# A change to a kernel

A Trainium2 kernel in raw Bass. Each change is traced through the code before it is run; then its result is given, and at the end why.

## The inputs

From the reference program:

~~~python
kernel_name = 'mk_early_fusion_d1_tok_img768_r4_32cb4b'
~~~

The reference program's inputs, by name, type and shape:

~~~text
x: float32 [64, 3, 224, 224]
txt: float32 [64, 32, 192]
L0_tok_W: float32 [192, 768]
L0_tok_b: float32 [192]
L0_tok_class_token: float32 [1, 192]
L0_tok_pos_embed: float32 [197, 192]
L0_attn_Wq: float32 [192, 768]
L0_attn_Wk: float32 [192, 768]
L0_attn_Wv: float32 [192, 384]
L0_attn_Wg: float32 [192, 384]
L0_attn_Wo: float32 [384, 192]
L0_attn_gn_weight: float32 [384]
L0_attn_gn_bias: float32 [384]
L0_ffn_gate_w: float32 [8, 192]
L0_ffn_gate_b: float32 [8]
L0_ffn_W1: float32 [8, 192, 192]
L0_ffn_B1: float32 [8, 192]
L0_ffn_W3: float32 [8, 192, 192]
L0_ffn_B3: float32 [8, 192]
L0_ffn_W2: float32 [8, 96, 192]
L0_ffn_B2: float32 [8, 192]
L0_ffn_Ws1: float32 [192, 192]
L0_ffn_Bs1: float32 [192]
L0_ffn_Ws3: float32 [192, 192]
L0_ffn_Bs3: float32 [192]
L0_ffn_Ws2: float32 [96, 192]
L0_ffn_Bs2: float32 [192]
~~~

## The kernel

This version passes the check below. Parts that the changes do not touch are left out, as marked.

~~~python
from contextlib import ExitStack
import concourse.bass as bass
from concourse import mybir
P = 128
F32 = mybir.dt.float32
F32R = mybir.dt.float32r
ALU = mybir.AluOpType
ACT = mybir.ActivationFunctionType
AX_X = mybir.AxisListType.X
IMAGES = 64
PAIRS = IMAGES // 2
D = 192
DB = D - P
PATCHES = 196
PDIM = 768
PCH = PDIM // P
TXT = 32
T = PATCHES + 1 + TXT
TT = 2 * T
SECOND = T - P
CH = 4
IMG_ROWS1 = P - TXT
H = 6
DQK = 128
DV = 64
HV = H * DV
HVC = HV // P
SC = T + (T - P)
E = 8
G = 4
I = 96
E1 = E + 1
HID = E1 * I
FC = -(-HID // P)
# ... lines 35 to 39 left out
LO_ROW = 32
W_V = 2 * H * DQK
W_G = W_V + HV
# ... lines 43 to 57 stand in the diff
    ctx = ExitStack()
    with ctx:
        def sb(name, shape, dt=F32):
            return ctx.enter_context(nc.sbuf_tensor(name, shape, dt))
        def sem(name):
            return ctx.enter_context(nc.semaphore(name))
# ... lines 64 to 70 stand in the diff
        b_13 = sb("b_13", [P, FC, 4])
        ident = sb("ident", [P, P])
        heads64 = sb("heads64", [P, P])
        rot_tab = sb("rot_tab", [P, 4, T])
        mask = sb("mask", [P, H, SC])
        sel = sb("sel", [P, FC, P], F32R)
# ... lines 77 to 89 stand in the diff
        hid2 = sb("hid2", [P, CH, D])
        outp = sb("outp", [P, CH, D])
# ... lines 92 to 95 left out
        mv2 = sb("mv2", [P, CH, 2])
        rstd2 = sb("rstd2", [P, CH])
# ... lines 98 to 107 stand in the diff
        prob = sb("prob", [P, 2, SC])
        rbn = sb("rbn", [P, 2 * HVC, 6])
        rmv = sb("rmv", [P, 2 * HVC, 2])
# ... lines 111 to 124 stand in the diff
            return qk[:, 4 * c, :]
        def gate(c):
            return qk[:, 4 * c + 1, :]
        psA = ctx.enter_context(nc.psum_tensor("psA", [P, 4, 512], F32))
        psF = ctx.enter_context(nc.psum_tensor("psF", [P, 4, 512], F32))
# ... lines 130 to 133 left out
        s_zero = sem("s_zero")
        s_set = sem("s_set")
        s_sel = sem("s_sel")
# ... lines 137 to 143 left out
        s_x1T = sem("s_x1T")
        s_x1hi = sem("s_x1hi")
# ... lines 146 to 152 left out
        s_gproj = sem("s_gproj")
# ... lines 154 to 166 left out
        s_res = sem("s_res")
        s_ln2 = sem("s_ln2")
        s_rstd2 = sem("s_rstd2")
        s_norm2 = sem("s_norm2")
        s_x2T = sem("s_x2T")
# ... lines 172 to 177 stand in the diff
        s_combhi = sem("s_combhi")
        s_comblo = sem("s_comblo")
        s_spread = sem("s_spread")
        s_weight = sem("s_weight")
        s_up = sem("s_up")
        s_up1 = sem("s_up1")
        s_prod = sem("s_prod")
# ... lines 185 to 187 left out
        s_glu = sem("s_glu")
        s_exout = sem("s_exout")
        s_down = sem("s_down")
        s_out = sem("s_out")
        s_store = sem("s_store")
        QKV = 2 * H + CH
        LN_OPS = 2 * CH + 1
        GN_OPS = 16
# ... lines 196 to 202 stand in the diff
            return not isinstance(p, int) or p > 0
        def body(steps, p):
            ahead = not isinstance(p, int) or p < PAIRS - 1
            def do(name, *args):
                if name in steps:
                    steps[name](*args)
            def ex(name, *args):
                if later(p):
                    do(name, p - 1, *args)
            def nxt(name):
# ... lines 213 to 247 stand in the diff
                    steps[name](0)
            body(steps, 0)
            body(steps, 1)
# ... lines 251 to 259 stand in the diff
        @block.sync
        def _(sp):
            n = [0]
            def const(dst, src):
                n[0] += 1
                sp.dma_start(dst, src).then_inc(s_const, 16)
            for i in range(2 * len(PIECES)):
                lo, hi = PIECES[i // 2]
# ... lines 268 to 299 left out
            def load(p):
                if later(p):
                    sp.wait_ge(s_tok, nth(1, p, -1))
                else:
                    sp.wait_ge(s_zero, 1)
                sp.dma_start(patch[:, :, 1:1 + PATCHES], a["patches"][bass.ds(p, 1), :, :, :].rearrange(
                    "a p c t -> (a p) c t")).then_inc(s_patch, 16)
            def embed_text(p):
                if later(p):
                    sp.wait_ge(s_hid2, nth(2, p, -1))
# ... lines 310 to 329 stand in the diff
            def project(p, n):
                if n < 2 * H:
                    pool.wait_ge(s_swap, 2 * nth(2 * H, p, n))
                    s = swap[:, n % 2, :].rearrange("p (b t) -> p b t", b=2)
                    k = 2 * (n % 2) + 1
                    nc.gpsimd.tensor_tensor(s, s, rot_tab[:, k:k + 1, :].to_broadcast([P, 2, T]),
# ... lines 336 to 340 left out
            def attn_scale(p):
                for c in range(HVC):
                    pool.wait_ge(s_scaled, nth(2 * HVC, p, 2 * c + 1))
# ... lines 344 to 362 stand in the diff
                lo, hi = PIECES[i // 2]
                dst = (wA_hi if i % 2 == 0 else wB_hi)[:, lo:hi]
                act.wait_ge(s_stage[i % 2], (16 if i % 2 == 0 else 32) * (i // 2 + 1))
# ... lines 366 to 372 stand in the diff
                if later(p):
                    act.wait_ge(s_gproj, nth(HVC, p, -1))
# ... lines 375 to 380 stand in the diff
                if n < 2 * H:
                    if n >= 2 or later(p):
                        act.wait_ge(s_rot, nth(2 * H, p, n - 2))
                    nc.scalar.activation(swap[0:64, n % 2, :], bank[64:P, 0:TT], ACT.Copy).then_inc(s_swap, 1)
                    nc.scalar.activation(swap[64:P, n % 2, :], bank[0:64, 0:TT], ACT.Copy).then_inc(s_swap, 1)
                else:
                    if n == 2 * H and later(p):
                        act.wait_ge(s_pv, nth(2 * H, p, -1))
                    nc.scalar.activation(val[:, n - 2 * H, :], bank[:, 0:HV], ACT.Copy).then_inc(s_val, 1)
            def mix(p, h):
                if h % 2 == 1:
                    c = h // 2
                    act.wait_ge(s_pv, nth(2 * H, p, 2 * h + 1))
                    nc.scalar.activation(ret(c), psA[:, 3 - c % 2, 0:TT], ACT.Copy).then_inc(s_ret, 1)
            def attn_gate(p):
                for c in range(HVC):
                    act.wait_ge(s_gproj, nth(HVC, p, c))
                    nc.scalar.activation(gate(c), psA[:, c, 0:TT], ACT.Tanh, scale=0.5).then_inc(s_tanh, 1)
            def split2(p):
# ... lines 400 to 409 stand in the diff
            def combine(p):
# ... lines 411 to 440 stand in the diff
                dve.wait_ge(s_whi, i + 1)
                if i % 2 == 0:
# ... lines 443 to 449 stand in the diff
            nc.vector.tensor_tensor(embed[:, 0, :], embed[:, 0, :], hid[:, 0, :], ALU.add).then_inc(s_set, 1)
            nc.vector.tensor_tensor(embed[0:IMG_ROWS1, 1, :], embed[0:IMG_ROWS1, 1, :], hid[0:IMG_ROWS1, 1, :],
                                    ALU.add).then_inc(s_set, 1)
# ... lines 453 to 459 stand in the diff
                dve.wait_ge(s_tok, nth(1, p, 0))
                nc.vector.tensor_tensor(hid4[:, :, 0, :], psA[:, 0:2, 0:D],
                                        embed[:, 0:1, :].to_broadcast([P, 2, D]), ALU.add).then_inc(s_hid, 1)
                nc.vector.tensor_tensor(hid4[0:IMG_ROWS1, :, 1, :], psA[0:IMG_ROWS1, 0:2, D:2 * D],
                                        embed[0:IMG_ROWS1, 1:2, :].to_broadcast([IMG_ROWS1, 2, D]),
                                        ALU.add).then_inc(s_hid, 1)
            def layer_norm(p, src, bn, mv, rstd, s_stat, s_rstd, s_done):
# ... lines 467 to 473 left out
                nc.vector.tensor_tensor(rstd[:, :], mv[:, :, 1], rstd[:, :], ALU.add).then_inc(s_stat, 1)
                dve.wait_ge(s_rstd, nth(1, p, 0))
                for c in range(CH):
                    nc.vector.tensor_scalar(normed[:, c, :], src[:, c, :], mv[:, c, 0:1], rstd[:, c:c + 1],
                                            ALU.subtract, ALU.mult).then_inc(s_done, 1)
# ... lines 479 to 511 stand in the diff
                        dve.wait_ge(s_wo, nth(2, p, -1))
                    k = 2 * (n % 2)
                    nc.vector.tensor_tensor(qk[:, n, :].rearrange("p (b t) -> p b t", b=2),
# ... lines 515 to 522 stand in the diff
                    dve.wait_ge(s_score, nth(2 * H, p, n))
                    if h > 0 or later(p):
                        dve.wait_ge(s_pv, nth(2 * H, p, n - 2))
                    nc.vector.tensor_tensor(prob[:, b, :], psA[:, b, 0:SC], mask[:, h, :], ALU.mult).then_inc(s_prob, 1)
            def mix(p, h):
# ... lines 528 to 532 left out
            def group_norm(p):
# ... lines 534 to 540 left out
                for i in range(2 * HVC):
                    last = nc.vector.bn_aggr(rmv[:, i, :], rbn[:, i, :])
# ... lines 543 to 557 left out
            def attn_scale(p):
# ... lines 559 to 581 left out
            def route(p):
# ... lines 583 to 589 left out
                def rank(values, n, ties, out):
# ... lines 591 to 594 left out
                    b_ = cmp_b[:, 0:CH * n * n]
# ... lines 596 to 598 left out
                    link(nc.vector.tensor_tensor(b4, other, own, ALU.is_equal))
                    link(nc.vector.tensor_tensor(by_row(b_, n * n), by_row(b_, n * n),
# ... lines 601 to 608 stand in the diff
                dve.wait_ge(s_exp, nth(1, p, 0))
                link(nc.vector.reduce_sum(few[:, 1, 0:CH], by_row(lg[:, 1, :], E), axis=AX_X))
                link(nc.vector.reciprocal(few[:, 2, 0:CH], few[:, 1, 0:CH]))
                link(nc.vector.tensor_tensor(by_row(lg[:, 2, :], E), by_row(lg[:, 1, :], E),
                                             few[:, 2, 0:CH, None].to_broadcast([P, CH, E]), ALU.mult))
                link(nc.vector.tensor_tensor(by_row(lg[:, 3, :], E), by_row(lg[:, 2, :], E),
# ... lines 615 to 621 left out
                rank(lg[:, 4, :], E, tie_e[:, :], lg[:, 0, :])
                if later(p):
                    dve.wait_ge(s_combT, nth(1, p, -1))
                nc.vector.scalar_tensor_tensor(comb[:, :, 0:E], by_row(lg[:, 0, :], E), 2.0, by_row(lg[:, 2, :], E),
                                               ALU.is_lt, ALU.mult).then_inc(s_top, 1)
# ... lines 627 to 648 stand in the diff
                dve.wait_ge(s_prod, nth(2 * FC, p, 2 * c + 1))
# ... lines 650 to 696 stand in the diff
                    pe.wait_ge(s_hid2, nth(2, p, -1))
                for b in range(2):
                    for k in range(2):
                        m, t0 = (P, 0) if k == 0 else (IMG_ROWS1, SECOND)
                        for c in range(PCH):
                            last = nc.tensor.matmul(psA[0:m, b, k * D:(k + 1) * D], patch[:, 2 * c + b, t0:t0 + m],
                                                    w_tok[:, c, :], start=(c == 0), stop=(c == PCH - 1))
                last.then_inc(s_tok, 1)
            def to_columns(bankA, bankB, s_done):
                for c in range(CH):
                    t = slice(row_col(c), row_col(c) + P)
                    last = nc.tensor.transpose(bankA[:, t], normed[:, c, 0:P], ident[:, :])
                last.then_inc(s_done, 1)
                for c in range(CH):
                    t = slice(row_col(c), row_col(c) + P)
                    last = nc.tensor.transpose(bankB[0:DB, t], normed[:, c, P:D], ident[:, :])
                last.then_inc(s_done, 1)
# ... lines 714 to 719 left out
            def project(p, n):
                bank = psA[:, n % 4, :]
# ... lines 722 to 724 left out
                elif n >= 4:
                    pe.wait_ge(s_swap, 2 * nth(2 * H, p, n - 4))
                    pe.wait_ge(s_cos, nth(2 * H, p, n - 4))
# ... lines 728 to 736 stand in the diff
                for b in range(2):
                    if h == 0:
                        pe.wait_ge(s_val, nth(CH, p, b))
                    else:
                        pe.wait_ge(s_prob, nth(2 * H, p, 2 * h - 2 + b))
                    t0 = b * T
# ... lines 743 to 746 left out
            def mix(p, h):
                c = h // 2
                bank = psA[:, 3 - c % 2, :]
                rows = slice(64 * (h % 2), 64 * (h % 2) + 64)
# ... lines 751 to 762 left out
            def group_norm(p):
                pe.wait_ge(s_ret, nth(HVC, p, HVC - 1))
                pe.wait_ge(s_gn, nth(GN_OPS, p, 8))
                nc.tensor.matmul(psA[:, 3, 0:4 * HVC], heads64[:, :], rmv[:, :, :].rearrange("p i s -> p (i s)"),
                                 start=True, stop=True).then_inc(s_gnsum, 1)
            def attn_gate(p):
# ... lines 769 to 775 stand in the diff
                    for k in range(2):
                        t0 = row_col(2 * b + k)
                        for c in range(HVC):
                            last = nc.tensor.matmul(psA[:, b, k * D:(k + 1) * D], ret(c)[:, t0:t0 + P], w_o[:, c, :],
                                                    start=(c == 0), stop=(c == HVC - 1))
                    last.then_inc(s_wo, 1)
# ... lines 782 to 839 stand in the diff
    pos = np.arange(T, dtype=np.float32)
    inv_freq = np.float32(1.0) / np.float32(10000.0) ** (np.arange(half, dtype=np.float32) / np.float32(half))
    angles = (inv_freq[:, None] * pos[None, :]).astype(np.float32).astype(np.float64)
    zeta = (np.arange(half, dtype=np.float64) + half) / DQK
    rot = np.zeros((P, 4, T), np.float32)
# ... lines 845 to 859 left out
    sel = np.zeros((P, FC * P), np.float32)
# ... lines 861 to 867 left out
def kernel(x, txt, L0_tok_W, L0_tok_b, L0_tok_class_token, L0_tok_pos_embed, L0_attn_Wq, L0_attn_Wk, L0_attn_Wv,
# ... lines 869 to 875 left out
    def f(v):
        return np.asarray(v)
    def experts(w, ws):
        return np.concatenate([f(w), f(ws)[None]]).transpose(1, 0, 2).reshape(D, HID, 2)
# ... lines 880 to 892 stand in the diff
    ps = 16
    patches = f(x).reshape(PAIRS, 2, 3, n, ps, n, ps).transpose(0, 2, 4, 6, 1, 3, 5)
    patches = patches.reshape(PAIRS, PCH, P, 2, PATCHES).transpose(0, 2, 1, 3, 4).reshape(PAIRS, P, PCH * 2, PATCHES)
# ... lines 896 to 918 left out
~~~

## The check

Each version is built for the chip and then run in the instruction-level simulator with its race detector on. The run must end, and the outputs must be finite and agree with the reference within bounds. A version can fail by a data race, a semaphore race, a deadlock, NaN or inf, wrong values, a read of memory that it has not written, or a refusal by the build. The simulator fills memory that was never written with NaN and refuses most reads of bytes that still belong to an earlier tile.

## Change 1, to the kernel above

~~~diff
--- before.py
+++ after.py
@@ -43,15 +43,20 @@
 W_F = W_G + HV
 def ffn_rows(c):
     return P if c < FC - 1 else LAST
-SPLIT = W_F + 4 * P
-W_R = SPLIT
-W_UP = SPLIT + E
-def ffn_col(c, part):
-    base = W_F if c == 0 else W_UP + (c - 1) * 4 * P
-    return base + part * ffn_rows(c)
-WCOLS = W_UP + 4 * (HID - P)
-UPC = WCOLS - W_UP
-PIECES = [(0, W_UP // 2), (W_UP // 2, W_UP), (W_UP, W_UP + UPC // 2), (W_UP + UPC // 2, WCOLS)]
+W_R = W_F
+W_UP = W_R + E
+WCOLS = W_UP + 4 * HID
+FFC = WCOLS - W_F
+PIECES = ([(i * W_F // 2, (i + 1) * W_F // 2) for i in range(2)]
+          + [(W_F + i * 1156, min(W_F + (i + 1) * 1156, WCOLS)) for i in range(3)])
+PIECE = max(b - a for a, b in PIECES)
+def up_col(c, part):
+    return W_UP + c * 4 * P + part * ffn_rows(c)
+ROUND = ([("logits",)] + [("up", 0, part) for part in range(4)] + [("route",)] + [("up", 1, part) for part in range(4)]
+         + [("combine",), ("spread", 0), ("spread", 1)]
+         + [x for c in range(2, FC) for x in [("up", c, part) for part in range(4)] + [("spread", c)]])
+def bank_of(*item):
+    return ROUND.index(item) % 4
 def row_col(c):
     return (c // 2) * T + (c % 2) * SECOND
 def fusion_kernel(nc, a):
@@ -64,7 +69,7 @@
         wA_hi = sb("wA_hi", [P, WCOLS], F32R)
         wA_lo = sb("wA_lo", [P, WCOLS], F32R)
         wB_hi = sb("wB_hi", [P, WCOLS], F32R)
-        wB_lo = sb("wB_lo", [P, UPC], F32R)
+        wB_lo = sb("wB_lo", [P, FFC], F32R)
         w_tok = sb("w_tok", [P, PCH, D])
         w_o = sb("w_o", [P, HVC, D])
         w_2 = sb("w_2", [P, FC, D])
@@ -77,13 +82,13 @@
         tie_g = sb("tie_g", [P, G * G])
         tie_e = sb("tie_e", [P, E * E])
         embed = sb("embed", [P, 2, D])
-        b_2f = sb("b_2f", [LO_ROW + E1, D])
         b_2hi = sb("b_2hi", [LO_ROW + E1, D], F32R)
         b_2lo = sb("b_2lo", [LO_ROW + E1, D], F32R)
         gate_b = sb("gate_b", [P, E])
         gn_w = sb("gn_w", [P, HVC])
         gn_b = sb("gn_b", [P, HVC])
         neg_half = sb("neg_half", [P, 2 * H])
+        zeros = sb("zeros", [P, 1, 1])
         patch = sb("patch", [P, PCH * 2, 1 + PATCHES])
         hid = sb("hid", [P, CH, D])
         normed = sb("normed", [P, CH, D])
@@ -98,10 +103,11 @@
         x1A_hi = sb("x1A_hi", [P, TT], F32R)
         x1A_lo = sb("x1A_lo", [P, TT], F32R)
         x1B = sb("x1B", [P, TT], F32R)
+        x1B_z = sb("x1B_z", [P, TT], F32R)
         x2A_hi = sb("x2A_hi", [P, TT], F32R)
         x2A_lo = sb("x2A_lo", [P, TT], F32R)
         x2B = sb("x2B", [P, TT], F32R)
-        x2B_up = sb("x2B_up", [P, TT], F32R)
+        x2B_z = sb("x2B_z", [P, TT], F32R)
         swap = sb("swap", [P, 2, TT])
         qk = sb("qk", [P, 2 * H, TT])
         val = sb("val", [P, CH, HV])
@@ -111,14 +117,15 @@
         gn = sb("gn", [P, 8, 2 * HVC])
         lg = sb("lg", [P, 5, CH * E])
         few = sb("few", [P, 6, CH * G])
-        cmp_a = sb("cmp_a", [P, CH * E * E])
-        cmp_b = sb("cmp_b", [P, CH * E * E])
+        flat = prob[:, :, :].rearrange("p b s -> p (b s)")
+        cmp_a, cmp_b = flat[:, 0:CH * E * E], flat[:, CH * E * E:2 * CH * E * E]
         comb = sb("comb", [P, CH, E1])
         combR = sb("combR", [64, TT], F32R)
         gT = sb("gT", [P, FC, TT])
         glu = sb("glu", [P, 2, 2, TT])
         th = sb("th", [P, TT])
-        stage = [gT[:, :, :].rearrange("p c t -> p (c t)")[:, i * (UPC // 2):(i + 1) * (UPC // 2)] for i in range(2)]
+        stage = [gT[:, :, :].rearrange("p c t -> p (c t)")[:, i * PIECE:(i + 1) * PIECE] for i in range(2)]
+        b_2f = prob[0:LO_ROW + E1, 0, 0:D]
         sel_in = qk[:, 0:2, :].rearrange("p a t -> p (a t)")[:, 0:FC * P]
         GN_IN, GN_MEAN, GN_SQ, GN_RSTD, GN_SCALE, GN_T, GN_SHIFT = range(7)
         def ret(c):
@@ -172,6 +179,8 @@
         s_x2hi = sem("s_x2hi")
         s_x2lo = sem("s_x2lo")
         s_logit = sem("s_logit")
+        s_lgcol = sem("s_lgcol")
+        s_lgrow = sem("s_lgrow")
         s_top = sem("s_top")
         s_exp = sem("s_exp")
         s_combT = sem("s_combT")
@@ -196,7 +205,7 @@
         TOP_OPS = 20
         CONSTS = 21
         SET_B2 = 1
-        SET_ALL = 7
+        SET_ALL = 10
         def nth(per_pair, p, k):
             return per_pair * p + (k + 1)
         def later(p):
@@ -213,35 +222,66 @@
                 if ahead:
                     do(name, p + 1)
             nxt("load")
-            ex("norm2")
-            for n in range(QKV):
-                do("project", p, n)
-                if n == 2:
-                    ex("split2")
-                if n == 4:
-                    ex("route")
-                if n == 8:
-                    ex("combine")
-                if n >= 9:
-                    ex("spread", n - 9)
-            for h in range(H + 1):
-                if h < H:
-                    do("score", p, h)
-                if h < 4:
-                    ex("expert", h)
-                if h > 0:
-                    do("mix", p, h - 1)
+            ex("logits")
+            ex("up", 0)
+            do("project", p, 0)
+            ex("act", 0)
+            do("project", p, 1)
+            ex("glu", 0)
+            ex("route")
+            do("project", p, 2)
+            do("project", p, 3)
+            ex("up", 1)
+            do("project", p, 4)
+            ex("act", 1)
+            do("project", p, 5)
+            ex("glu", 1)
+            ex("combine")
+            do("project", p, 6)
+            ex("spread", 0)
+            ex("spread", 1)
+            ex("residual")
+            for c, first, end in ((2, 7, 10), (3, 10, 13)):
+                do("project", p, first)
+                ex("up", c)
+                do("project", p, first + 1)
+                ex("spread", c)
+                ex("act", c)
+                do("project", p, first + 2)
+                ex("glu", c)
+            do("project", p, 13)
+            do("score", p, 0)
+            do("project", p, 14)
+            do("project", p, 15)
+            do("score", p, 1)
+            do("mix", p, 0)
+            for c, h in ((4, 2), (5, 4)):
+                ex("up", c)
+                do("score", p, h)
+                ex("spread", c)
+                ex("act", c)
+                do("mix", p, h - 1)
+                do("score", p, h + 1)
+                ex("glu", c)
+                do("mix", p, h)
+            do("mix", p, H - 1)
             do("group_norm", p)
             do("attn_gate", p)
-            ex("expert", 4)
+            ex("up", 6)
+            ex("spread", 6)
             do("attn_scale", p)
+            ex("act", 6)
             do("attn_out", p)
+            ex("glu", 6)
+            ex("down", 0)
             nxt("embed")
-            ex("expert", 5)
+            do("norm2", p)
+            ex("finish", 0)
+            do("split2", p)
             nxt("norm1")
-            ex("expert", 6)
+            ex("down", 1)
+            ex("finish", 1)
             nxt("split1")
-            ex("down")
         def program(eng, steps):
             for name in ("load", "embed", "norm1", "split1"):
                 if name in steps:
@@ -251,9 +291,10 @@
             with eng.Fori(2, PAIRS - 1) as p:
                 body(steps, p)
             body(steps, PAIRS - 1)
-            for name, args in ([("norm2", ()), ("split2", ()), ("route", ()), ("combine", ())]
-                               + [("spread", (c,)) for c in range(FC)]
-                               + [("expert", (c,)) for c in range(FC)] + [("down", ())]):
+            for name, *args in ([("logits",), ("up", 0), ("act", 0), ("glu", 0), ("route",), ("up", 1), ("act", 1),
+                                 ("glu", 1), ("combine",), ("spread", 0), ("spread", 1), ("residual",)]
+                                + [(s, c) for c in range(2, FC) for s in ("up", "spread", "act", "glu")]
+                                + [(s, b) for b in range(2) for s in ("down", "finish")]):
                 if name in steps:
                     steps[name](PAIRS - 1, *args)
         block = ctx.enter_context(nc.Block())
@@ -310,20 +351,20 @@
                 for b in range(2):
                     sp.dma_start(hid[IMG_ROWS1:P, 2 * b + 1, :], a["txt"][bass.ds(p * 2 + b, 1), :, :].rearrange(
                         "b t d -> (b t) d")).then_inc(s_txt, 16)
-            def down(p):
-                for b in range(2):
-                    sp.wait_ge(s_out, nth(2, p, b))
-                    img = a["out"][bass.ds(p * 2 + b, 1), :, :].rearrange("a t d -> (a t) d")
-                    sp.dma_start(img[0:P, :], outp[:, 2 * b, :]).then_inc(s_store, 16)
-                    sp.dma_start(img[P:T, :], outp[P - SECOND:P, 2 * b + 1, :]).then_inc(s_store, 16)
-            program(sp, {"load": load, "embed": embed_text, "down": down})
+            def finish(p, b):
+                sp.wait_ge(s_out, nth(2, p, b))
+                img = a["out"][bass.ds(p * 2 + b, 1), :, :].rearrange("a t d -> (a t) d")
+                sp.dma_start(img[0:P, :], outp[:, 2 * b, :]).then_inc(s_store, 16)
+                sp.dma_start(img[P:T, :], outp[P - SECOND:P, 2 * b + 1, :]).then_inc(s_store, 16)
+            program(sp, {"load": load, "embed": embed_text, "finish": finish})
             sp.wait_ge(s_store, 64 * PAIRS)
         @block.gpsimd
         def _(pool):
             nc.gpsimd.memset(patch[:, :, 0:1], 0.0).then_inc(s_zero, 1)
             nc.gpsimd.memset(comb[:, :, E:E1], 1.0).then_inc(s_zero, 1)
             nc.gpsimd.memset(neg_half[:, :], -0.5).then_inc(s_zero, 1)
-            pool.wait_ge(s_zero, 3)
+            nc.gpsimd.memset(zeros[:, :, :], 0.0).then_inc(s_zero, 1)
+            pool.wait_ge(s_zero, 4)
             def norm1(p):
                 pool.wait_ge(s_ln1, nth(LN_OPS, p, LN_OPS - 1))
                 nc.gpsimd.tensor_tensor(rstd1[:, :], rstd1[:, :], neg_half[:, 0:CH], ALU.pow).then_inc(s_rstd1, 1)
@@ -344,19 +385,21 @@
                     pool.wait_ge(s_gate, nth(HVC, p, c))
                     nc.gpsimd.tensor_tensor(ret(c), ret(c), gate(c), ALU.mult).then_inc(s_gated, 1)
             def norm2(p):
-                if later(p):
-                    pool.wait_ge(s_store, 64 * nth(1, p, -1))
                 pool.wait_ge(s_ln2, nth(LN_OPS, p, LN_OPS - 1))
                 nc.gpsimd.tensor_tensor(rstd2[:, :], rstd2[:, :], neg_half[:, 0:CH], ALU.pow).then_inc(s_rstd2, 1)
-                nc.gpsimd.tensor_copy(outp[:, :, :], hid2[:, :, :]).then_inc(s_res, 1)
-            def expert(p, c):
+            def residual(p):
+                if later(p):
+                    pool.wait_ge(s_store, 64 * nth(1, p, -1))
+                nc.gpsimd.tensor_tensor(outp[:, :, :], hid2[:, :, :], zeros[:, :, :].to_broadcast([P, CH, D]),
+                                        ALU.add).then_inc(s_res, 1)
+            def glu_(p, c):
                 r = ffn_rows(c)
                 pool.wait_ge(s_glu, nth(FC, p, c))
                 pool.wait_ge(s_weight, nth(FC, p, c))
                 nc.gpsimd.tensor_tensor(gT[0:r, c, :], gT[0:r, c, :], glu[0:r, c % 2, 1, :],
                                         ALU.mult).then_inc(s_exout, 1)
             program(pool, {"norm1": norm1, "project": project, "group_norm": group_norm,
-                           "attn_scale": attn_scale, "norm2": norm2, "expert": expert})
+                           "attn_scale": attn_scale, "norm2": norm2, "residual": residual, "glu": glu_})
         @block.scalar
         def _(act):
             for i in range(2 * len(PIECES)):
@@ -366,7 +409,7 @@
                 nc.scalar.activation(dst, stage[i % 2][:, 0:hi - lo], ACT.Copy).then_inc(s_whi, 1)
             act.wait_ge(s_const, 16 * CONSTS)
             act.wait_ge(s_set, SET_B2)
-            nc.scalar.activation(b_2hi[:, :], b_2f[:, :], ACT.Copy).then_inc(s_sel, 1)
+            nc.scalar.activation(b_2hi[:, :], b_2f, ACT.Copy).then_inc(s_sel, 1)
             nc.scalar.activation(sel[:, :, :].rearrange("p c r -> p (c r)"), sel_in, ACT.Copy).then_inc(s_sel, 1)
             def split1(p):
                 act.wait_ge(s_x1T, nth(2, p, 0))
@@ -375,6 +418,7 @@
                 nc.scalar.activation(x1A_hi[:, :], psA[:, 2, 0:TT], ACT.Copy).then_inc(s_x1hi, 1)
                 act.wait_ge(s_x1T, nth(2, p, 1))
                 nc.scalar.activation(x1B[0:DB, :], psA[0:DB, 3, 0:TT], ACT.Copy).then_inc(s_x1hi, 1)
+                nc.scalar.activation(x1B_z[0:DB, :], psA[0:DB, 3, 0:TT], ACT.Copy).then_inc(s_x1hi, 1)
             def project(p, n):
                 bank = psA[:, n % 4, :]
                 act.wait_ge(s_proj, nth(QKV, p, n))
@@ -400,10 +444,15 @@
                 act.wait_ge(s_x2T, nth(2, p, 0))
                 if later(p):
                     act.wait_ge(s_up, nth(4 * FC, p, -1))
-                nc.scalar.activation(x2A_hi[:, :], psF[:, 0, 0:TT], ACT.Copy).then_inc(s_x2hi, 1)
+                nc.scalar.activation(x2A_hi[:, :], psF[:, 2, 0:TT], ACT.Copy).then_inc(s_x2hi, 1)
                 act.wait_ge(s_x2T, nth(2, p, 1))
-                nc.scalar.activation(x2B[0:DB, :], psF[0:DB, 1, 0:TT], ACT.Copy).then_inc(s_x2hi, 1)
-                nc.scalar.activation(x2B_up[DB:P, :], psF[0:DB, 1, 0:TT], ACT.Copy).then_inc(s_x2hi, 1)
+                nc.scalar.activation(x2B[0:DB, :], psF[0:DB, 3, 0:TT], ACT.Copy).then_inc(s_x2hi, 1)
+                nc.scalar.activation(x2B_z[DB:P, :], psF[0:DB, 3, 0:TT], ACT.Copy).then_inc(s_x2hi, 1)
+            def logits(p):
+                act.wait_ge(s_logit, nth(1, p, 0))
+                if later(p):
+                    act.wait_ge(s_glu, nth(FC, p, -1))
+                nc.scalar.activation(th[0:E, :], psF[0:E, bank_of("logits"), 0:TT], ACT.Copy).then_inc(s_lgcol, 1)
             def route(p):
                 act.wait_ge(s_top, nth(TOP_OPS, p, 1))
                 nc.scalar.activation(lg[:, 1, :], lg[:, 0, :], ACT.Exp).then_inc(s_exp, 1)
@@ -411,30 +460,33 @@
                 act.wait_ge(s_combT, nth(1, p, 0))
                 if later(p):
                     act.wait_ge(s_down, nth(2, p, -1))
-                nc.scalar.activation(combR[0:E1, :], psF[0:E1, 3, 0:TT], ACT.Copy).then_inc(s_combhi, 1)
+                nc.scalar.activation(combR[0:E1, :], psF[0:E1, bank_of("combine"), 0:TT], ACT.Copy).then_inc(s_combhi, 1)
             def spread(p, c):
                 r = ffn_rows(c)
                 act.wait_ge(s_spread, nth(FC, p, c))
-                nc.scalar.activation(gT[0:r, c, :], psF[0:r, c % 4, 0:TT], ACT.Copy).then_inc(s_weight, 1)
-            def expert(p, c):
+                nc.scalar.activation(gT[0:r, c, :], psF[0:r, bank_of("spread", c), 0:TT], ACT.Copy).then_inc(s_weight, 1)
+            def act_(p, c):
                 r = ffn_rows(c)
                 if c >= 2 or later(p):
                     act.wait_ge(s_exout, nth(FC, p, c - 2))
                 for part in range(2):
                     act.wait_ge(s_up, nth(4 * FC, p, 4 * c + part))
-                    nc.scalar.activation(glu[0:r, c % 2, part, :], psF[0:r, part, 0:TT], ACT.Identity,
+                    nc.scalar.activation(glu[0:r, c % 2, part, :], psF[0:r, bank_of("up", c, part), 0:TT], ACT.Identity,
                                          bias=b_13[0:r, c, part:part + 1]).then_inc(s_up1, 1)
+                if c == 0:
+                    act.wait_ge(s_lgrow, nth(1, p, 0))
                 act.wait_ge(s_clip, nth(2 * FC, p, 2 * c))
                 if c >= 1 or later(p):
                     act.wait_ge(s_glu, nth(FC, p, c - 1))
                 nc.scalar.activation(th[0:r, :], glu[0:r, c % 2, 0, :], ACT.Tanh, scale=ALPHA / 2).then_inc(s_sig, 1)
             program(act, {"split1": split1, "project": project, "mix": mix, "attn_gate": attn_gate,
-                          "split2": split2, "route": route, "combine": combine, "spread": spread,
-                          "expert": expert})
+                          "split2": split2, "logits": logits, "route": route, "combine": combine,
+                          "spread": spread, "act": act_})
         @block.vector
         def _(dve):
-            nc.vector.memset(b_2f[:, :], 0.0).then_inc(s_set, 1)
-            nc.vector.memset(combR[:, :].bitcast(mybir.dt.uint32), 0).then_inc(s_set, 1)
+            nc.vector.memset(b_2f, 0.0).then_inc(s_set, 1)
+            for rows in (combR[:, :], x1B_z[DB:P, :], x2B_z[0:DB, :], wB_lo[0:DB, W_F:FFC]):
+                nc.vector.memset(rows.bitcast(mybir.dt.uint32), 0).then_inc(s_set, 1)
             for i in range(2 * len(PIECES)):
                 lo, hi = PIECES[i // 2]
                 st = stage[i % 2][:, 0:hi - lo]
@@ -443,7 +495,7 @@
                     nc.vector.tensor_tensor(wA_lo[:, lo:hi], st, wA_hi[:, lo:hi].bitcast(F32),
                                             ALU.subtract).then_inc(s_wlo, 1)
                 else:
-                    r, off = (0, 0) if hi <= W_UP else (DB, W_UP)
+                    r, off = (0, 0) if hi <= W_F else (DB, W_F)
                     nc.vector.tensor_tensor(wB_lo[r:r + DB, lo - off:hi - off], st[r:r + DB, :],
                                             wB_hi[r:r + DB, lo:hi].bitcast(F32), ALU.subtract).then_inc(s_wlo, 1)
             dve.wait_ge(s_const, 16 * CONSTS)
@@ -453,7 +505,7 @@
             nc.vector.tensor_scalar(gn_w[:, :], gn[:, GN_IN, 0:HVC], 0.5, None, ALU.mult).then_inc(s_set, 1)
             nc.vector.tensor_scalar(gn_b[:, :], gn[:, GN_IN, HVC:2 * HVC], 0.5, None, ALU.mult).then_inc(s_set, 1)
             dve.wait_ge(s_sel, 1)
-            nc.vector.tensor_tensor(b_2lo[:, :], b_2f[:, :], b_2hi[:, :].bitcast(F32), ALU.subtract).then_inc(s_set, 1)
+            nc.vector.tensor_tensor(b_2lo[:, :], b_2f, b_2hi[:, :].bitcast(F32), ALU.subtract).then_inc(s_set, 1)
             dve.wait_ge(s_set, SET_ALL)
             hid4 = hid[:, :, :].rearrange("p (b k) d -> p b k d", k=2)
             def embed_image(p):
@@ -479,33 +531,34 @@
             def norm1(p):
                 dve.wait_ge(s_hid, nth(2, p, 1))
                 dve.wait_ge(s_txt, 32 * nth(1, p, 0))
-                if not isinstance(p, int) or p > 1:
-                    dve.wait_ge(s_x2T, nth(2, p - 2, 1))
+                if later(p):
+                    dve.wait_ge(s_x2T, nth(2, p, -1))
                 layer_norm(p, hid, bn1, mv1, rstd1, s_ln1, s_rstd1, s_norm1)
             def norm2(p):
-                if not isinstance(p, int) or p < PAIRS - 1:
-                    dve.wait_ge(s_x1T, nth(2, p + 1, 1))
+                dve.wait_ge(s_x1T, nth(2, p, 1))
                 dve.wait_ge(s_hid2, nth(2, p, 1))
                 layer_norm(p, hid2, bn2, mv2, rstd2, s_ln2, s_rstd2, s_norm2)
             def split1(p):
-                dve.wait_ge(s_x1hi, nth(2, p, 0))
+                dve.wait_ge(s_x1hi, nth(3, p, 0))
                 nc.vector.tensor_tensor(x1A_lo[:, :], psA[:, 2, 0:TT], x1A_hi[:, :].bitcast(F32),
                                         ALU.subtract).then_inc(s_x1lo, 1)
-                dve.wait_ge(s_x1hi, nth(2, p, 1))
+                dve.wait_ge(s_x1hi, nth(3, p, 2))
                 nc.vector.tensor_tensor(x1B[DB:P, :], psA[0:DB, 3, 0:TT], x1B[0:DB, :].bitcast(F32),
                                         ALU.subtract).then_inc(s_x1lo, 1)
             def split2(p):
                 dve.wait_ge(s_x2hi, nth(3, p, 0))
-                nc.vector.tensor_tensor(x2A_lo[:, :], psF[:, 0, 0:TT], x2A_hi[:, :].bitcast(F32),
+                nc.vector.tensor_tensor(x2A_lo[:, :], psF[:, 2, 0:TT], x2A_hi[:, :].bitcast(F32),
                                         ALU.subtract).then_inc(s_x2lo, 1)
                 dve.wait_ge(s_x2hi, nth(3, p, 2))
-                nc.vector.tensor_tensor(x2B[DB:P, :], psF[0:DB, 1, 0:TT], x2B[0:DB, :].bitcast(F32),
+                nc.vector.tensor_tensor(x2B[DB:P, :], psF[0:DB, 3, 0:TT], x2B[0:DB, :].bitcast(F32),
                                         ALU.subtract).then_inc(s_x2lo, 1)
             def add_sin(p, n):
                 dve.wait_ge(s_cos, nth(2 * H, p, n))
                 dve.wait_ge(s_sin, nth(2 * H, p, n))
                 nc.vector.tensor_tensor(qk[:, n, :], qk[:, n, :], swap[:, n % 2, :], ALU.add).then_inc(s_rot, 1)
             def project(p, n):
+                if 1 <= n <= 2 * H:
+                    add_sin(p, n - 1)
                 if n < 2 * H:
                     dve.wait_ge(s_swap, 2 * nth(2 * H, p, n))
                     if n == 0 and later(p):
@@ -515,8 +568,6 @@
                                             psA[:, n % 4, 0:TT].rearrange("p (b t) -> p b t", b=2),
                                             rot_tab[:, k:k + 1, :].to_broadcast([P, 2, T]),
                                             ALU.mult).then_inc(s_cos, 1)
-                if 1 <= n <= 2 * H:
-                    add_sin(p, n - 1)
             def score(p, h):
                 for b in range(2):
                     n = 2 * h + b
@@ -601,8 +652,8 @@
                                                  ties[:, None, :].to_broadcast([P, CH, n * n]), ALU.mult))
                     link(nc.vector.tensor_tensor(a_, a_, b_, ALU.add))
                     link(nc.vector.reduce_sum(out, a_.rearrange("p (i j) -> p i j", j=n), axis=AX_X))
-                logits = psF[:, 2, 0:CH * E]
-                dve.wait_ge(s_logit, nth(1, p, 0))
+                logits = psF[:, bank_of("route"), 0:CH * E]
+                dve.wait_ge(s_lgrow, nth(1, p, 0))
                 link(nc.vector.reduce_max(few[:, 0, 0:CH], by_row(logits, E), axis=AX_X))
                 link(nc.vector.tensor_tensor(by_row(lg[:, 0, :], E), by_row(logits, E),
                                              few[:, 0, 0:CH, None].to_broadcast([P, CH, E]), ALU.subtract))
@@ -627,22 +678,23 @@
                 assert k[0] + 1 == TOP_OPS, k[0]
             def combine(p):
                 dve.wait_ge(s_combhi, nth(1, p, 0))
-                nc.vector.tensor_tensor(combR[LO_ROW:LO_ROW + E1, :], psF[0:E1, 3, 0:TT],
+                nc.vector.tensor_tensor(combR[LO_ROW:LO_ROW + E1, :], psF[0:E1, bank_of("combine"), 0:TT],
                                         combR[0:E1, :].bitcast(F32), ALU.subtract).then_inc(s_comblo, 1)
-            def expert_glu(p, c):
+            def glu_(p, c):
                 r = ffn_rows(c)
                 odd = glu[0:r, c % 2, 1, :]
                 dve.wait_ge(s_sig, nth(FC, p, c))
                 dve.wait_ge(s_lin, nth(FC, p, c))
                 nc.vector.scalar_tensor_tensor(odd, th[0:r, :], 1.0, odd, ALU.add, ALU.mult).then_inc(s_glu, 1)
-            def expert(p, c):
+            def act_(p, c):
                 r = ffn_rows(c)
                 even, odd = glu[0:r, c % 2, 0, :], glu[0:r, c % 2, 1, :]
                 for part in range(2):
                     x = glu[0:r, c % 2, part, :]
                     dve.wait_ge(s_up, nth(4 * FC, p, 4 * c + 2 + part))
                     dve.wait_ge(s_up1, nth(2 * FC, p, 2 * c + part))
-                    nc.vector.scalar_tensor_tensor(x, psF[0:r, 2 + part, 0:TT], b_13[0:r, c, 2 + part:3 + part], x,
+                    nc.vector.scalar_tensor_tensor(x, psF[0:r, bank_of("up", c, 2 + part), 0:TT],
+                                                   b_13[0:r, c, 2 + part:3 + part], x,
                                                    ALU.add, ALU.mult).then_inc(s_prod, 1)
                 dve.wait_ge(s_prod, nth(2 * FC, p, 2 * c))
                 nc.vector.tensor_scalar(even, even, LIMIT, None, ALU.min).then_inc(s_clip, 1)
@@ -650,47 +702,40 @@
                 nc.vector.tensor_scalar(odd, odd, LIMIT, -LIMIT, ALU.min, ALU.max).then_inc(s_clip, 1)
                 dve.wait_ge(s_clip, nth(2 * FC, p, 2 * c + 1))
                 nc.vector.scalar_tensor_tensor(odd, odd, 1.0, even, ALU.add, ALU.mult).then_inc(s_lin, 1)
-                expert_glu(p, c)
-            def down(p):
-                for b in range(2):
-                    dve.wait_ge(s_down, nth(2, p, b))
-                    if b == 0:
-                        dve.wait_ge(s_res, nth(1, p, 0))
-                    rows = outp[:, 2 * b:2 * b + 2, :]
-                    nc.vector.tensor_tensor(rows, psF[:, b, 0:2 * D].rearrange("p (k d) -> p k d", k=2), rows,
-                                            ALU.add).then_inc(s_out, 1)
+            def finish(p, b):
+                dve.wait_ge(s_down, nth(2, p, b))
+                if b == 0:
+                    dve.wait_ge(s_res, nth(1, p, 0))
+                rows = outp[:, 2 * b:2 * b + 2, :]
+                nc.vector.tensor_tensor(rows, psF[:, b, 0:2 * D].rearrange("p (k d) -> p k d", k=2), rows,
+                                        ALU.add).then_inc(s_out, 1)
             program(dve, {"embed": embed_image, "norm1": norm1, "split1": split1, "project": project,
                           "score": score, "mix": mix, "group_norm": group_norm, "attn_gate": attn_gate,
                           "attn_scale": attn_scale, "attn_out": attn_out, "norm2": norm2, "split2": split2,
-                          "route": route, "combine": combine, "expert": expert, "down": down})
+                          "route": route, "combine": combine, "act": act_, "glu": glu_, "finish": finish})
         @block.tensor
         def _(pe):
             pe.wait_ge(s_const, 16 * CONSTS)
-            pe.wait_ge(s_zero, 3)
+            pe.wait_ge(s_zero, 4)
             pe.wait_ge(s_wlo, 2 * len(PIECES))
             pe.wait_ge(s_set, SET_ALL)
             pe.wait_ge(s_sel, 2)
-            def low_b(w0, w1):
-                if w0 < W_UP:
-                    return wB_lo[0:DB, w0:w1], slice(0, DB)
-                return wB_lo[DB:P, w0 - W_UP:w1 - W_UP], slice(DB, P)
-            def weights_by_tokens(out, w0, m, xA_hi, xA_lo, xB, xB_up):
+            def weights_by_tokens(out, w0, m, xA_hi, xA_lo, xB, xB_z):
                 w = slice(w0, w0 + m)
-                wlo, rows = low_b(w0, w0 + m)
-                xlo = (xB if rows.start == 0 else xB_up)[rows, :]
+                lo = slice(w0, w0 + m) if w0 < W_F else slice(w0 - W_F, w0 - W_F + m)
                 nc.tensor.matmul(out, wA_hi[:, w], xA_hi[:, :], start=True, stop=False)
                 nc.tensor.matmul(out, wA_lo[:, w], xA_hi[:, :], start=False, stop=False)
                 nc.tensor.matmul(out, wA_hi[:, w], xA_lo[:, :], start=False, stop=False)
                 nc.tensor.matmul(out, wB_hi[:, w], xB[:, :], start=False, stop=False)
-                return nc.tensor.matmul(out, wlo, xlo, start=False, stop=True)
-            def tokens_by_weights(out, c, w0, m, xA_hi, xA_lo, xB):
+                return nc.tensor.matmul(out, wB_lo[:, lo], xB_z[:, :], start=False, stop=True)
+            def tokens_by_weights(out, c, w0, m, xA_hi, xA_lo, xB, xB_z):
                 w = slice(w0, w0 + m)
                 t = slice(row_col(c), row_col(c) + P)
                 nc.tensor.matmul(out, xA_hi[:, t], wA_hi[:, w], start=True, stop=False)
                 nc.tensor.matmul(out, xA_hi[:, t], wA_lo[:, w], start=False, stop=False)
                 nc.tensor.matmul(out, xA_lo[:, t], wA_hi[:, w], start=False, stop=False)
                 nc.tensor.matmul(out, xB[:, t], wB_hi[:, w], start=False, stop=False)
-                return nc.tensor.matmul(out, xB[0:DB, t], wB_lo[0:DB, w], start=False, stop=True)
+                return nc.tensor.matmul(out, xB_z[:, t], wB_lo[:, w], start=False, stop=True)
             def embed_(p):
                 pe.wait_ge(s_patch, 16 * nth(1, p, 0))
                 if later(p):
@@ -728,9 +773,9 @@
                 if n < 2 * H:
                     head, k = n // 2, n % 2
                     w0 = k * H * DQK + head * DQK
-                    last = weights_by_tokens(bank[:, 0:TT], w0, P, x1A_hi, x1A_lo, x1B, None)
+                    last = weights_by_tokens(bank[:, 0:TT], w0, P, x1A_hi, x1A_lo, x1B, x1B_z)
                 else:
-                    last = tokens_by_weights(bank[:, 0:HV], n - 2 * H, W_V, HV, x1A_hi, x1A_lo, x1B)
+                    last = tokens_by_weights(bank[:, 0:HV], n - 2 * H, W_V, HV, x1A_hi, x1A_lo, x1B, x1B_z)
                 last.then_inc(s_proj, 1)
             def score(p, h):
                 pe.wait_ge(s_rot, nth(2 * H, p, 2 * h + 1))
@@ -769,7 +814,7 @@
                 for c in range(HVC):
                     if c < 2:
                         pe.wait_ge(s_prob, nth(2 * H, p, 2 * H - 2 + c))
-                    weights_by_tokens(psA[:, c, 0:TT], W_G + c * P, P, x1A_hi, x1A_lo, x1B, None).then_inc(s_gproj, 1)
+                    weights_by_tokens(psA[:, c, 0:TT], W_G + c * P, P, x1A_hi, x1A_lo, x1B, x1B_z).then_inc(s_gproj, 1)
             def attn_out(p):
                 pe.wait_ge(s_gated, nth(HVC, p, HVC - 1))
                 for b in range(2):
@@ -782,58 +827,83 @@
             def split2(p):
                 pe.wait_ge(s_norm2, nth(CH, p, CH - 1))
                 if later(p):
-                    pe.wait_ge(s_out, nth(2, p, -1))
-                to_columns(psF[:, 0, :], psF[:, 1, :], s_x2T)
+                    pe.wait_ge(s_exout, nth(FC, p, -1))
+                to_columns(psF[:, 2, :], psF[:, 3, :], s_x2T)
+            def bank_for(p, *item):
+                i = ROUND.index(item)
+                if i < 2:
+                    if later(p):
+                        pe.wait_ge(s_out, nth(2, p, -2 + i))
+                elif i == 2:
+                    pe.wait_ge(s_x2lo, nth(2, p, 0))
+                elif i == 3:
+                    pe.wait_ge(s_x2lo, nth(2, p, 1))
+                else:
+                    kind, *at = ROUND[i - 4]
+                    if kind == "logits":
+                        pe.wait_ge(s_lgcol, nth(1, p, 0))
+                    elif kind == "route":
+                        pe.wait_ge(s_top, nth(TOP_OPS, p, 1))
+                    elif kind == "combine":
+                        pe.wait_ge(s_comblo, nth(1, p, 0))
+                    elif kind == "spread":
+                        pe.wait_ge(s_weight, nth(FC, p, at[0]))
+                    elif at[1] < 2:
+                        pe.wait_ge(s_up1, nth(2 * FC, p, 2 * at[0] + at[1]))
+                    else:
+                        pe.wait_ge(s_prod, nth(2 * FC, p, 2 * at[0] + at[1] - 2))
+                return psF[:, i % 4, :]
+            def logits(p):
+                pe.wait_ge(s_x2lo, nth(2, p, 1))
+                bank = bank_for(p, "logits")
+                weights_by_tokens(bank[0:E, 0:TT], W_R, E, x2A_hi, x2A_lo, x2B, x2B_z).then_inc(s_logit, 1)
             def route(p):
-                pe.wait_ge(s_x2lo, nth(2, p, 1))
+                bank = bank_for(p, "route")
+                pe.wait_ge(s_lgcol, nth(1, p, 0))
                 for c in range(CH):
-                    last = tokens_by_weights(psF[:, 2, c * E:(c + 1) * E], c, W_R, E, x2A_hi, x2A_lo, x2B)
-                last.then_inc(s_logit, 1)
+                    last = nc.tensor.transpose(bank[:, c * E:(c + 1) * E], th[0:E, row_col(c):row_col(c) + P],
+                                               ident[0:E, 0:E])
+                last.then_inc(s_lgrow, 1)
             def combine(p):
+                bank = bank_for(p, "combine")
                 pe.wait_ge(s_top, nth(TOP_OPS, p, TOP_OPS - 1))
                 for c in range(CH):
-                    last = nc.tensor.transpose(psF[0:E1, 3, row_col(c):row_col(c) + P], comb[:, c, :], ident[:, :])
+                    last = nc.tensor.transpose(bank[0:E1, row_col(c):row_col(c) + P], comb[:, c, :], ident[:, :])
                 last.then_inc(s_combT, 1)
             def spread(p, c):
                 r = ffn_rows(c)
+                bank = bank_for(p, "spread", c)
                 if c == 0:
                     pe.wait_ge(s_comblo, nth(1, p, 0))
-                    pe.wait_ge(s_x2hi, nth(3, p, 2))
-                elif c >= 4:
-                    pe.wait_ge(s_weight, nth(FC, p, c - 4))
-                nc.tensor.matmul(psF[0:r, c % 4, 0:TT], sel[0:LO_ROW + E1, c, 0:r], combR[0:LO_ROW + E1, :],
+                nc.tensor.matmul(bank[0:r, 0:TT], sel[0:LO_ROW + E1, c, 0:r], combR[0:LO_ROW + E1, :],
                                  start=True, stop=True).then_inc(s_spread, 1)
-            def expert(p, c):
+            def up(p, c):
                 r = ffn_rows(c)
                 for part in range(4):
-                    if c == 0:
-                        pe.wait_ge(s_weight, nth(FC, p, FC - 1)) if part == 0 else None
-                    elif part < 2:
-                        pe.wait_ge(s_up1, nth(2 * FC, p, 2 * (c - 1) + part))
-                    else:
-                        pe.wait_ge(s_prod, nth(2 * FC, p, 2 * (c - 1) + part - 2))
-                    weights_by_tokens(psF[0:r, part, 0:TT], ffn_col(c, part), r, x2A_hi, x2A_lo, x2B,
-                                      x2B_up).then_inc(s_up, 1)
-            def down(p):
-                for b in range(2):
-                    pe.wait_ge(s_up1, nth(2 * FC, p, 2 * FC - 2 + b))
-                    for k in range(2):
-                        t0 = row_col(2 * b + k)
-                        out = psF[:, b, k * D:(k + 1) * D]
-                        cw = combR[0:LO_ROW + E1, t0:t0 + P]
-                        nc.tensor.matmul(out, cw, b_2hi[:, :], start=True, stop=False)
-                        nc.tensor.matmul(out, cw, b_2lo[:, :], start=False, stop=False)
-                        for c in range(FC):
-                            r = ffn_rows(c)
-                            if b == 0 and k == 0:
-                                pe.wait_ge(s_exout, nth(FC, p, c))
-                            last = nc.tensor.matmul(out, gT[0:r, c, t0:t0 + P], w_2[0:r, c, :],
-                                                    start=False, stop=(c == FC - 1))
-                    last.then_inc(s_down, 1)
+                    bank = bank_for(p, "up", c, part)
+                    weights_by_tokens(bank[0:r, 0:TT], up_col(c, part), r, x2A_hi, x2A_lo, x2B,
+                                      x2B_z).then_inc(s_up, 1)
+            def down(p, b):
+                for k in range(2):
+                    t0 = row_col(2 * b + k)
+                    out = psF[:, b, k * D:(k + 1) * D]
+                    cw = combR[0:LO_ROW + E1, t0:t0 + P]
+                    if b == 0 and k == 0:
+                        pe.wait_ge(s_weight, nth(FC, p, FC - 1))
+                        pe.wait_ge(s_prod, nth(2 * FC, p, 2 * FC - 1))
+                    nc.tensor.matmul(out, cw, b_2hi[:, :], start=True, stop=False)
+                    nc.tensor.matmul(out, cw, b_2lo[:, :], start=False, stop=False)
+                    for c in range(FC):
+                        r = ffn_rows(c)
+                        if b == 0 and k == 0:
+                            pe.wait_ge(s_exout, nth(FC, p, c))
+                        last = nc.tensor.matmul(out, gT[0:r, c, t0:t0 + P], w_2[0:r, c, :],
+                                                start=False, stop=(c == FC - 1))
+                last.then_inc(s_down, 1)
             program(pe, {"embed": embed_, "split1": split1, "project": project, "score": score, "mix": mix,
                          "group_norm": group_norm, "attn_gate": attn_gate, "attn_out": attn_out,
-                         "split2": split2, "route": route, "combine": combine, "spread": spread,
-                         "expert": expert, "down": down})
+                         "split2": split2, "logits": logits, "route": route, "combine": combine,
+                         "spread": spread, "up": up, "down": down})
 def _tables():
     import numpy as np
     half = DQK // 2
@@ -880,13 +950,11 @@
     up1, up3 = experts(L0_ffn_W1, L0_ffn_Ws1), experts(L0_ffn_W3, L0_ffn_Ws3)
     bias1 = np.concatenate([f(L0_ffn_B1), f(L0_ffn_Bs1)[None]]).reshape(HID, 2)
     bias3 = np.concatenate([f(L0_ffn_B3), f(L0_ffn_Bs3)[None]]).reshape(HID, 2)
-    cols = [f(L0_attn_Wq), f(L0_attn_Wk), f(L0_attn_Wv), f(L0_attn_Wg)]
+    cols = [f(L0_attn_Wq), f(L0_attn_Wk), f(L0_attn_Wv), f(L0_attn_Wg), f(L0_ffn_gate_w).T]
     b_13 = np.zeros((P, FC, 4), np.float32)
     for c in range(FC):
         r = slice(c * P, c * P + ffn_rows(c))
         cols += [up1[:, r, 0], up1[:, r, 1], up3[:, r, 0], up3[:, r, 1]]
-        if c == 0:
-            cols.append(f(L0_ffn_gate_w).T)
         b_13[0:ffn_rows(c), c, 0:2] = bias1[r]
         b_13[0:ffn_rows(c), c, 2:4] = bias3[r]
     n = 14
~~~

### Trace

1. Hunks in order.
- Layout: `W_R = W_F` and `W_UP = W_R + E`. `PIECES` goes from 4 to 5 entries, and `ROUND`/`bank_of` rotate the psF banks.
- SBUF: `wB_lo` becomes `[P, FFC]`. `x1B_z`, `x2B_z` and `zeros` are new. `cmp_a`, `cmp_b` and `b_2f` become views of `prob`, and `stage` uses `PIECE`.
- Semaphores: `s_lgcol` and `s_lgrow` are new, and `SET_ALL` goes from 7 to 10.
- `body` and the epilogue have a new order, with `expert` split into `up`/`act`/`glu` and `down` into `down`/`finish`.
- SP: `finish(p, b)`. Pool: zeros memset, `residual`, `glu_`.
- ACT: third `s_x1hi`, x2 from psF banks 2 and 3, `logits`, `act_`.
- DVE: memsets, swapped norm waits, `add_sin` earlier, `act_`, `glu_`, `finish`.
- PE: full-height low matmuls, `bank_for`, `logits`, transposing `route`, `up`, `down(p, b)`.
- Host: router columns move before the up columns.

2. Layout numbers. W_F = 1536 + 384 + 384 = 2304, W_R = 2304, W_UP = 2312, WCOLS = 2312 + 3456 = 5768 and FFC = 3464. The pieces are (0,1152), (1152,2304), (2304,3460), (3460,4616) and (4616,5768), so PIECE = 1156. Two stages take 2312 of the 3206 columns of gT. The host order q, k, v, g, gate_w, then up per chunk matches `up_col`.

3. Does a full-height low matmul read unwritten bytes? `wB_lo` rows 0..63 receive columns 0..2303 from the first two pieces, and the memset covers 2304..3463. Rows 64..127 receive 0..3463. `x1B_z` is data over rows 0..63 and zero below. `x2B_z` is zero over rows 0..63 and data in 64..127. Every product is finite and the half that does not belong is multiplied by zero.

4. Counts. `s_set` gets 1 (b_2f) + 4 memsets + 2 embed + 2 gn + 1 b_2lo = 10, equal to SET_ALL. `s_zero` reaches 4. `s_x1hi` is 3 per pair, and `split1` on DVE waits `nth(3, p, 0)` and `nth(3, p, 2)`. The PE waits at the start of `project` are left out.

5. Space. The changes are +2080 (`wB_lo`), +1832 (`x1B_z`), +4 (`zeros`), -2048 (`cmp_*`) and -768 (`b_2f`), or +1100 bytes. Sum by groups, in bytes:
- three wide weights 69216, `wB_lo` 13856
- w_tok, w_o and w_2 12288
- b_13, ident and heads64 1136
- rot_tab 3664, mask 7920, sel 3584, embed 1536, b_2hi and b_2lo 1536
- patch 9456, four hid-like 12288, eight x buffers 14656
- swap 3664, qk 21984, val 6144, prob 2640, lg and few 1024
- combR 1832, gT 12824, glu 7328, th 1832, comb 144

That is 210552. Small statistics and tables, some with assumed shapes because their lines are left out, add about 1100. The total of about 211652 lies below about 208 KiB, so it appears to fit.

6. `prob` as scratch. `prob` has 660 columns and the comparisons use 512. In `route(p-1)`, could mix of pair p-1 still read `prob`? DVE `project(p, 0)` earlier waits `s_wo`, which PE raises after every mix, and TensorE matmuls complete in program order. The startup read of b_2f is covered by `s_sel` and SET_ALL.

7. `normed`. `norm2(p)` waits for `s_x1T` of p. `norm1(p+1)` waits for `s_x2T` at 2(p+1), which is `split2(p)`, placed before it. The order holds.

8. Does `th` shared by `logits` and `act` create a cycle? ACT `act_(0)` does its two Identity copies first, then waits `s_lgrow`. PE reaches `route` after `up 0` and projections 0 and 1. Its bank wait is index 5 - 4 = 1, `("up", 0, 0)`, so `s_up1`, which the first Identity supplies. `s_lgcol` comes from ACT `logits`, earlier. No cycle here. The transposes take `th[0:8, 128 columns]` with `ident[0:8, 0:8]` and fit `[128, 8]` outputs.

9. Rotation by hand. logits is 0, up 0 is 1..4, route 5, up 1 is 6..9, combine 10, spread 0 is 11, spread 1 is 12. For c = 2, up is 13..16 and spread is 17. c = 3 gives 18..21 and 22, and c = 6 gives 33..36 and 37.
Spread 0 waits on item 7, `("up", 1, 1)`, which ACT `act_(1)` has already passed. Spread 1 waits on item 8, `("up", 1, 2)`, so `s_prod` from DVE `act_(1)`, also earlier.

10. Can spread 2 get its bank? On PE, `bank_for(p, "spread", 2)` has i = 17 and reads ROUND[13] = `("up", 2, 0)`. `at[1]` is 0, so the branch is `pe.wait_ge(s_up1, nth(2 * FC, p, 2 * at[0] + at[1]))`. For pair 0 that is `s_up1 >= 5`.
`s_up1` is raised only in ACT `act_`, two per chunk. Chunks 0 and 1 give 4, so the fifth increment is the first Identity of `act_(0, 2)`.

11. ACT's order in `body(1)` for c = 2 is `ex("up", c)` (no ACT step), `project(1, 8)`, `ex("spread", c)`, then `ex("act", c)`. ACT `spread(0, 2)` begins with `act.wait_ge(s_spread, nth(FC, p, c))`, that is `s_spread >= 3`. Spreads 0 and 1 gave 2, and the third increment is on PE's spread 2 matmul, which stands behind the `s_up1 >= 5` wait.
PE needs ACT's `act_(0, 2)`. ACT cannot reach it before its own `spread(0, 2)`, which needs PE. Each waits for the other.

12. Could anything break that? The only other user of `s_up1` on DVE is a wait. ACT and PE each run their own stream in order, and these waits sit in those streams. The epilogue list has the same order, `for s in ("up", "spread", "act", "glu")`. The cycle is independent of timing and recurs for every c >= 2.

13. Is it reached? `body(0)` skips all `ex` steps because `later(0)` is false. Its score 0 after projection 13 waits, besides `s_rot`, only for val 0 and 1, and mix follows projection 15. `split2(0)` uses psF banks 2 and 3, and logits follows after `s_x2lo`. In `body(1)`, up 2 part 0 waits on item 9, `("up", 1, 3)`, and part 3 on item 12, spread 1's `s_weight`. Both are supplied, so PE arrives at spread 2.

14. Remaining places. `down` waits for all `s_weight` and all `s_prod`, covering banks 0 and 1, and `split2` waits for all `s_exout`, covering banks 2 and 3. The `hid2` guard in DVE `attn_out` is in left-out lines. These stay behind the circular wait as risks.

15. Forecast: the certain fault is the circular wait between PE and ACT at spread 2 of pair 0, inside `body(1)`. No earlier race or refusal was found in the printed lines. The run is expected to stop there.

Verdict before the run: it deadlocks (chance of passing: 3 in 100).

### Result

The version deadlocked.

~~~text
DeadlockException: Deadlock detected!
simulate(): machine quiescent with 16 timeline(s) still parked — deadlock:
  core 0 I-109: parked on SemWait { wait: SyncWait { sync_type: semaphore, id: 137, ant_name: Some("s_hid2"), wait_mode: sem_ge_imm, wait_value: Some(4), wait_reg: None }, receive_overhead_ns: 0 }
  core 0 I-1702: parked on SemWait { wait: SyncWait { sync_type: semaphore, id: 121, ant_name: Some("s_sin"), wait_mode: sem_ge_imm, wait_value: Some(15), wait_reg: None }, receive_overhead_ns: 7 }
  core 0 I-244: parked on SemWait { wait: SyncWait { sync_type: semaphore, id: 154, ant_name: Some("s_weight"), wait_mode: sem_ge_imm, wait_value: Some(1), wait_reg: None }, receive_overhead_ns: 35 }
  core 0 I-3477: parked on SemWait { wait: SyncWait { sync_type: semaphore, id: 156, ant_name: Some("s_up1"), wait_mode: sem_ge_imm, wait_value: Some(3), wait_reg: None }, receive_overhead_ns: 12 }
  core 0 I-688: parked on SemWait { wait: SyncWait { sync_type: semaphore, id: 122, ant_name: Some("s_rot"), wait_mode: sem_ge_imm, wait_value: Some(15), wait_reg: None }, receive_overhead_ns: 8 }
[cut]
~~~

## Trying a fix

The printed part of the cut message closes a cycle before the one in steps 10 to 12. PE `combine(0)` waits `s_up1` 3, `bank_for` item 6. ACT, before `act_(0, 1)`, waits `s_rot` 15 in `project(1, 4)`. DVE waits `s_sin` 15 in `add_sin(1, 2)`. Pool, before `project(1, 2)`, waits `s_weight` 1 in `glu_(0, 0)`; that needs spread 0, behind PE `combine`. `ex("glu", 0)` set it off, and `ex("glu", 1)` repeats it. Pool must multiply chunks 0 and 1 after their spreads; DVE's half stays early because it frees `th`. The cycle of steps 10 to 12 lies behind: ACT must run `act` before `spread` for every c >= 2, in three places of `body` and in the epilogue.

~~~diff
--- before.py
+++ after.py
@@ -246,6 +246,6 @@
                 ex("up", c)
                 do("project", p, first + 1)
+                ex("act", c)
                 ex("spread", c)
-                ex("act", c)
                 do("project", p, first + 2)
                 ex("glu", c)
@@ -259,6 +259,6 @@
                 ex("up", c)
                 do("score", p, h)
+                ex("act", c)
                 ex("spread", c)
-                ex("act", c)
                 do("mix", p, h - 1)
                 do("score", p, h + 1)
@@ -269,7 +269,7 @@
             do("attn_gate", p)
             ex("up", 6)
-            ex("spread", 6)
             do("attn_scale", p)
             ex("act", 6)
+            ex("spread", 6)
             do("attn_out", p)
             ex("glu", 6)
@@ -294,5 +294,5 @@
             for name, *args in ([("logits",), ("up", 0), ("act", 0), ("glu", 0), ("route",), ("up", 1), ("act", 1),
                                  ("glu", 1), ("combine",), ("spread", 0), ("spread", 1), ("residual",)]
-                                + [(s, c) for c in range(2, FC) for s in ("up", "spread", "act", "glu")]
+                                + [(s, c) for c in range(2, FC) for s in ("up", "act", "spread", "glu")]
                                 + [(s, b) for b in range(2) for s in ("down", "finish")]):
                 if name in steps:
@@ -393,5 +393,5 @@
                 nc.gpsimd.tensor_tensor(outp[:, :, :], hid2[:, :, :], zeros[:, :, :].to_broadcast([P, CH, D]),
                                         ALU.add).then_inc(s_res, 1)
-            def glu_(p, c):
+            def weigh(p, c):
                 r = ffn_rows(c)
                 pool.wait_ge(s_glu, nth(FC, p, c))
@@ -399,6 +399,13 @@
                 nc.gpsimd.tensor_tensor(gT[0:r, c, :], gT[0:r, c, :], glu[0:r, c % 2, 1, :],
                                         ALU.mult).then_inc(s_exout, 1)
+            def spread(p, c):
+                if c < 2:
+                    weigh(p, c)
+            def glu_(p, c):
+                if c >= 2:
+                    weigh(p, c)
             program(pool, {"norm1": norm1, "project": project, "group_norm": group_norm,
-                           "attn_scale": attn_scale, "norm2": norm2, "residual": residual, "glu": glu_})
+                           "attn_scale": attn_scale, "norm2": norm2, "spread": spread, "residual": residual,
+                           "glu": glu_})
         @block.scalar
         def _(act):
~~~

Pool now reaches `project(1, 2)` without a weight, and each `s_exout` still comes in chunk order, before ACT reuses its `glu` slot in chunk c + 2. For c >= 2 the first Identity raises `s_up1` before ACT waits for `s_spread`. At chunk 4, PE needs only that Identity to reach mix 1, which releases DVE's score 2 and then `s_clip`. No count or space changes. The risk is a race or a stale guard in left-out lines, hidden so far by the deadlock. Chance of passing: 80 in 100.

The patched version passed the check.

The pass confirms the combined reordering in the simulator; it was not run on a chip. The text before the patch says too much of `ex("glu", 1)`: it does not repeat the cycle. It stands after `project(p, 5)`, and nothing that PE, ACT or DVE does up to `spread` 1 waits for Pool's `project(p, 6)` in the printed lines, so only chunk 0's multiply had to move. The patch cures both circular waits, but no hunk was tested alone, so the run does not prove that the `act` and `spread` swaps were needed. For c >= 2 it orders more than the cycle needs: ACT's copy in `spread` now also waits behind `s_clip` and the Tanh, where by the printed lines a place right after the Identities would break the cycle too.

## Why change 1 failed

The rule comes from the code: each engine runs its stream in order, so no wait may stand ahead of work that its own increment needs. For a rotated bank, on an engine that does both, the work that frees it must precede the wait for its next user. Pool's wait for `s_weight` broke the same rule by way of its projections. Before the change every `spread` preceded every `expert`. By the Trainium skill's overview, separate instruction streams meet only at semaphores, so a chip would hang too; not run.

The trace in hindsight. Right outcome, incomplete cause: steps 10 to 12 decided it with a PE–ACT cycle at spread 2, real in the code, which the failing run never reached.
Step 9, "which ACT `act_(1)` has already passed": ACT stopped at `project(1, 4)`, before it. The same step's "also earlier" for DVE's `act_(1)` fails too: DVE stopped at `add_sin(1, 2)` in `project(1, 3)`.
Step 13, "Both are supplied, so PE arrives at spread 2": PE stopped at `combine`, with only 2 increments of `s_up1` given.
Step 15, "The run is expected to stop there": it stopped earlier, at `combine`.
Pool's `glu_` against its projections was never traced. The patched version mends both cycles. Steps 5 and 14 rested partly on left-out lines.

To carry over. When steps of two pairs are interleaved in one shared program order, list for every engine, Pool included, what each blocking wait holds back. Follow the held-back increments around all engines from the first moved step, before examining later rounds.
